# A change to a kernel

A Trainium2 kernel in raw Bass. Each change is traced through the code before it is run; then its result is given, and at the end why.

## The inputs

From the reference program:

~~~python
kernel_name = 'mk_conv_seq_d4_conv_nchw512_r2_7fae48'
~~~

The reference program's inputs, by name, type and shape:

~~~text
x: float32 [4, 256, 32, 32]
L0_conv_Wq: float32 [32, 256]
L0_conv_bq: float32 [32]
L0_conv_Wk: float32 [32, 256]
L0_conv_bk: float32 [32]
L0_conv_Wv: float32 [256, 256]
L0_conv_bv: float32 [256]
L0_conv_gamma: float32 [1]
L1_conv_gn_scale: float32 [256]
L1_conv_gn_bias: float32 [256]
L1_conv_wq: float32 [256, 256]
L1_conv_bq: float32 [256]
L1_conv_wk: float32 [256, 256]
L1_conv_bk: float32 [256]
L1_conv_wv: float32 [256, 256]
L1_conv_bv: float32 [256]
L1_conv_wo: float32 [256, 256]
L1_conv_bo: float32 [256]
L2_conv_ln1_g: float32 [256]
L2_conv_ln1_b: float32 [256]
L2_conv_wq: float32 [256, 256]
L2_conv_wkv: float32 [256, 64]
L2_conv_wo: float32 [256, 256]
L2_conv_ln2_g: float32 [256]
L2_conv_ln2_b: float32 [256]
L2_conv_ff_ln1_g: float32 [256]
L2_conv_ff_ln1_b: float32 [256]
L2_conv_ff_w1: float32 [256, 256]
L2_conv_ff_b1: float32 [256]
L2_conv_ff_ln2_g: float32 [256]
L2_conv_ff_ln2_b: float32 [256]
L2_conv_ff_w2: float32 [256, 256]
L2_conv_ff_b2: float32 [256]
L3_conv_norm_g: float32 [256]
L3_conv_norm_b: float32 [256]
L3_conv_wq: float32 [256, 256]
L3_conv_bq: float32 [256]
L3_conv_wk: float32 [256, 256]
L3_conv_bk: float32 [256]
L3_conv_wv: float32 [256, 256]
L3_conv_bv: float32 [256]
L3_conv_wo: float32 [256, 256]
L3_conv_bo: float32 [256]
~~~

## The kernel

This version passes the check below. Parts that the changes do not touch are left out, as marked.

~~~python
from contextlib import ExitStack
import concourse.bass as bass
from concourse import mybir
F32 = mybir.dt.float32
F32R = mybir.dt.float32r
BF16 = mybir.dt.bfloat16
ALU = mybir.AluOpType
ACT = mybir.ActivationFunctionType
AX_X = mybir.AxisListType.X
P = 128
B, C, N = 4, 256, 1024
CT = C // P
NT = N // P
HALF = 512
NB = N // HALF
TPH = HALF // P
# ... lines 17 to 19 left out
SLOTS = 4
ACC = 3
VECS = ["L0_bv", "L1_g", "L1_b", "L1_bq", "L1_bk", "L1_bv", "L1_bo", "L2_ln1_g", "L2_ln1_b",
# ... lines 23 to 29 stand in the diff
FEED_FORWARD = ("wo", "ln2b", "f1b", "ta", "w1", "f2b", "tg", "w2")
FILLS = ("xt", "xn", "q2", "kv", "vt", "wo", "ta", "w1", "tg", "w2")
LAG = 2
NORM_PIECES = 6
def attention_order(layer):
# ... lines 35 to 41 stand in the diff
            out.append(("s", i + 3))
        if TPH - 1 <= i < NT - 1:
            out.append(("o", 0, i - TPH + 1))
    if layer != "L1":
        out[-2:] = [out[-1], out[-2]]
    last = [("o", 1, i) for i in range(TPH)]
    if layer == "L1":
        last = [("xt", 0), last[0], last[1], ("xn", 0), last[2], ("q2", 0), last[3]]
# ... lines 50 to 53 left out
        hg, ib = blocks[k]
# ... lines 55 to 73 left out
    for k, (hg, ib) in enumerate(blocks):
# ... lines 75 to 100 left out
def ring_units():
    units = []
    last = [-1] * SLOTS
    def add(name, eng, held):
        s = min((s for s in range(SLOTS) if s != ACC or not held), key=lambda s: last[s])
        last[s] = len(units)
        units.append((name, eng, s, (0, 1)))
    def accumulated(name, eng, banks):
        last[ACC] = len(units)
        units.append((name, eng, ACC, banks))
    def attention(l):
        held = False
        for e in attention_order(l):
            held = held or e == ("s", NT - 2)
            if e[0] == "o":
                ct, j0 = divmod(e[2] * TPH, NT)
# ... lines 117 to 125 left out
    for l in ("L1", "L3"):
        if l == "L3":
            held = False
            for e in causal_schedule():
# ... lines 130 to 134 left out
                        accumulated(event_name(e), "act", (0, 1))
                        held = e[1] + 1 < len(causal_blocks())
# ... lines 137 to 144 stand in the diff
    kinds = ("q", "k", "v", "t", "xn", "kv", "ta")
    return [u[0] for u in units if u[0].split(".")[1].rstrip("0123456789") in kinds]
def build(nc, t):
# ... lines 148 to 166 left out
    H_PARTS = 5
# ... lines 168 to 176 left out
    with ExitStack() as ctx:
        def sem(name):
            return ctx.enter_context(nc.semaphore(name))
        top = [(nc.sbuf_base + 31) // 32 * 32]
        def region(kib):
            at = top[0]
            top[0] += kib * 1024
            return at
        def place(name, shape, at, dtype=F32):
# ... lines 186 to 189 left out
        def shared(name, shape, at, dtype=F32):
            return place(name, shape, at, dtype)[0]
        def sb(name, shape, dtype=F32):
            tensor, end = place(name, shape, top[0], dtype)
            top[0] = (end + 31) // 32 * 32
            return tensor
        def pair(name, shape, at=None):
            size = 4
            for d in shape[1:]:
                size *= d
            if at is None:
                return sb(f"{name}_hi", shape, F32R), sb(f"{name}_lo", shape, F32R)
# ... lines 202 to 212 stand in the diff
        probs = shared("probs", [P, 2, N], r_p)
        probsT = pair("probsT", [P, NB, NT, HALF], r_t)
        h_full = shared("h_full", [P, CT, N], r_p)
        y = shared("y", [P, CT, N], r_k + 8 * KIB)
        q2 = pair("q2", [P, HG, N], r_q)
        ks = shared("ks", [P, N], r_k, F32R)
        max_rows = shared("max_rows", [P, 2, HALF], r_k + 4 * KIB, F32R)
        max_cols = shared("max_cols", [P, 2, TPH, P], r_k + 8 * KIB)
        sums = shared("sums", [P, 2, HALF], r_k + 12 * KIB)
        heads_out = pair("heads_out", [P, HG, N], r_v)
# ... lines 223 to 232 left out
            return tensor
        raw_qk0 = raw("raw_qk0", [P, 2, CT, P])
# ... lines 235 to 250 stand in the diff
        wo2, ffw1, ffw2 = pair("wo2", [P, HG, C]), pair("ffw1", [P, CT, C]), pair("ffw2", [P, CT, C])
        bq2, bkv2 = sb("bq2", [P, HG]), sb("bkv2", [P, 1])
        bqk0 = sb("bqk0", [P, 2])
        gamma = sb("gamma", [P, 1])
        ln1_scaled = sb("ln1_scaled", [P, CT])
        vecs = sb("vecs", [P, len(VECS), CT])
        rows = sb("rows", [P, len(ROWS), C])
        consts = sb("consts", [P, 3, P])
        ones = sb("ones", [P, DH])
        half_neg = sb("half_neg", [P, 4])
# ... lines 261 to 266 stand in the diff
        gn_sq, gn_sc, gn_msc, gn_nb = (sb(f"gn_{s}", [P, CT]) for s in ("sq", "sc", "msc", "nb"))
        var_eps, rstd = sb("var_eps", [P, NORMS, 4]), sb("rstd", [P, NORMS, 4])
        ln_stats, ln_mv = sb("ln_stats", [P, NORMS, TPH, 6]), sb("ln_mv", [P, NORMS, TPH, 2])
# ... lines 270 to 277 left out
        ring = ctx.enter_context(nc.psum_tensor("ring", [P, SLOTS, 2, HALF], F32))
        acc = ring[:, ACC, :, :]
        weights_in = {l: sem(f"weights_in_{l}") for l in ("L0", "L1", "L2", "L3")}
# ... lines 281 to 284 left out
        y_free = sem("y_free")
        ring_filled = sem("ring_filled")
# ... lines 287 to 289 left out
        row_max_ready = sem("row_max_ready")
# ... lines 291 to 293 left out
        h_hi, h_lo = sem("h_hi"), sem("h_lo")
# ... lines 295 to 305 left out
        prep_hi = sem("prep_hi")
# ... lines 307 to 310 left out
        def slot(name):
            return ring[:, where[name][0], :, :]
        def flat(name):
            return slot(name).rearrange("p b n -> p (b n)")
        def wait_read(eng, b, name):
            e = reader[name]
            eng.wait_ge(act_read if e == "act" else dve_read, (b + 1) * total[e] + rank[name])
        def wait_filled(eng, b, name):
            eng.wait_ge(ring_filled, b * U + (number[name] + 1))
        def wait_hi(eng, b, name):
            eng.wait_ge(hi_ready, b * SPLITS + (half_no[name] + 1))
        def vec(name, ct):
            return vecs[:, VECS.index(name), ct:ct + 1]
# ... lines 324 to 328 left out
        ], "L1": [], "L2": [], "L3": []}
        LOADS["L0"].append((bqk0[:, :], t["L0_bqk"]))
        for i in range(2):
# ... lines 332 to 338 stand in the diff
        LOADS["L2"].append((rows[:, :, :], t["rows"].partition_broadcast(P)))
        def wait_loaded(eng, group):
            eng.wait_ge(weights_in[group], 16 * len(LOADS[group]))
        SPLIT = {"L0": [(raw_qk0[:, i, c, :], wqk0, (i, c), 1.0)
                        for i in range(2) for c in range(CT)] + [(raw_v0[:, c, :], wv0, (c,), gamma[:, 0:1])
                                                                  for c in range(CT)], "L2": []}
        for c in range(CT):
            SPLIT["L2"] += [(raw_q2[:, c, :], wq2, (c,), ln1_scaled[:, c:c + 1]),
                            (raw_kv2[:, c, :], wkv2, (c,), vec("L2_ln1_g", c)),
# ... lines 348 to 361 stand in the diff
            x_dram = t["x"].rearrange("b (c p) h w -> b p c (h w)", p=P)
            y_dram = t["out"].rearrange("b (c p) h w -> b p c (h w)", p=P)
# ... lines 364 to 368 left out
            sp.sem_inc(y_free, 1)
            def moves(b):
                for ib in range(NB):
                    sl = slice(ib * HALF, (ib + 1) * HALF)
                    wait_read(sp, b, event_name(("q2", ib)))
                    for a in range(4):
                        for g, src in enumerate((q2[0], q2[0], q2[1])):
                            sp.dma_start(qs[DH * g:DH * (g + 1), ib, a::4, :].bitcast(F32),
                                         src[DH * a:DH * (a + 1), :, sl].bitcast(F32)).then_inc(stack_in[ib][a // 2], 16)
# ... lines 378 to 382 left out
                for ib in range(NB):
                    wait_read(sp, b, f"L3.o{ib}{CT - 1}")
                    sl = slice(ib * HALF, (ib + 1) * HALF)
                    sp.dma_start(y_dram[b][:, :, sl], y[:, :, sl]).then_inc(y_out, 16)
                sp.wait_ge(y_out, b * (16 * NB) + 16 * NB)
                sp.sem_inc(y_free, 1)
            with sp.Fori(0, B - 1) as b:
                wait_read(sp, b, f"L0.o{NB - 1}{CT - 1}")
# ... lines 391 to 423 left out
        def _(pe):
            mm = nc.tensor.matmul
            PASSES = ((0, 0), (0, 1), (1, 0))
            def open_unit(b, name):
                s, banks = where[name]
                before = {}
                for bank in banks:
                    same = [i for i, u in enumerate(units) if u[2] == s and bank in u[3]]
                    earlier = [i for i in same if i < number[name]]
                    i, back = (earlier[-1], 0) if earlier else (same[-1], 1)
                    key = (units[i][1], back)
                    before[key] = max(before.get(key, i), i)
                for (_, back), i in before.items():
                    wait_read(pe, b - back if back else b, units[i][0])
                return slot(name)
            def product(out, terms, first=True, last=True):
                every = [(w[i], m[j]) for w, m in terms for i, j in PASSES]
                for n, (w, m) in enumerate(every):
                    ins = mm(out, w, m, start=first and n == 0, stop=last and n == len(every) - 1)
                return ins
            def output_products(l, out):
                wait_loaded(pe, l)
                for ci in range(CT):
                    for m in range(CT):
                        mm(out[:, ci, 0:C], raws[l, "wv"][:, m, ci * P:(ci + 1) * P], raws[l, "woT"][:, m, :],
# ... lines 449 to 456 stand in the diff
            wait_loaded(pe, "L2")
            out = ring[:, 1, 0, :]
# ... lines 459 to 471 left out
            def project(b, name, weights, src, sl):
                o = open_unit(b, name)
                for bank, w in enumerate(weights):
                    last = product(o[:, bank, :], [([w(i, c) for i in (0, 1)], [s[:, c, sl] for s in src])
                                                   for c in range(CT)])
                last.then_inc(ring_filled, 1)
            def token_project(b, name, src, w, t0, n=TPH):
                o = open_unit(b, name).rearrange("p b (s c) -> p (b s) c", c=C)
                for i in range(n):
                    sl = slice((t0 + i) * P, (t0 + i + 1) * P)
                    last = product(o[:, i, :], [([s[:, c, sl] for s in src], [u[:, c, :] for u in w])
                                                for c in range(CT)])
                last.then_inc(ring_filled, 1)
            def full_attention(b, l):
                def scores(ti):
                    o = open_unit(b, f"{l}.s{ti}")
                    ts = slice(ti * P, (ti + 1) * P)
                    for hf in range(NB):
                        keys = slice(hf * HALF, (hf + 1) * HALF)
# ... lines 491 to 497 stand in the diff
                    o = open_unit(b, f"{l}.t{ti}").rearrange("p b (s n) -> p (b s) n", n=P)
                    pe.wait_ge(probs_scaled, b * (3 * NT) + FULL_NO[l] * NT + ti + 1)
                    for j in range(NT):
                        last = nc.tensor.transpose(o[:, j, :], probs[:, ti % 2, j * P:(j + 1) * P], ident)
                    last.then_inc(ring_filled, 1)
                def values(ib, quarter):
                    ct, j0 = divmod(quarter * TPH, NT)
                    if j0 == 0:
                        open_unit(b, f"{l}.o{ib}{ct}")
                    last = product(acc[:, ct, :], [([s[:, j, ct * P:(ct + 1) * P] for s in vt],
                                                    [s[:, ib, j, :] for s in probsT])
                                                   for j in range(j0, j0 + TPH)],
# ... lines 510 to 526 stand in the diff
                        _, ib, quarter = e
                        if quarter == 0:
# ... lines 529 to 532 left out
            def token_half(hf):
                return slice(hf * HALF, (hf + 1) * HALF)
            def both(w):
                return [lambda i, c, ms=slice(m * P, (m + 1) * P): w[i][:, c, ms] for m in range(CT)]
            def group_normed(b, l):
# ... lines 538 to 540 left out
                mm(o[:, 0, 0:2 * CT], group_mean, gn_in[:, :, :].rearrange("p c s -> p (c s)"),
                   start=True, stop=True).then_inc(ring_filled, 1)
                pe.wait_ge(h_hi, b * H_PARTS + 2 * n)
# ... lines 544 to 549 left out
                pe.wait_ge(h_lo, b * H_PARTS + 2 * n)
                for m in range(CT):
                    for c in range(CT):
# ... lines 553 to 561 stand in the diff
                if kind not in FILLS:
                    return
                name = event_name(e)
                sl = token_half(hf)
                t0, n = PARTS[hf]
                at = (t0 % TPH) * P
                if kind == "xt":
                    wait_read(pe, b, f"L1.o{hf}{CT - 1}")
# ... lines 570 to 574 left out
                    last.then_inc(ring_filled, 1)
                elif kind in ("xn", "ta", "tg"):
                    if kind == "xn":
                        t0, n = hf * TPH, TPH
                    pe.wait_ge(ln_ready, b * len(ready) + ready.index(e) + 1)
# ... lines 580 to 582 left out
                            last = nc.tensor.transpose(o[:, c, i * P:(i + 1) * P], an[:, t0 + i, c * P:(c + 1) * P],
                                                       ident)
                    last.then_inc(ring_filled, 1)
                elif kind == "q2":
                    wait_read(pe, b, f"L2.xn{hf}")
                    project(b, name, both(wq2), h, sl)
                elif kind == "kv":
                    project(b, name, [lambda i, c: wkv2[i][:, c, :]], h, sl)
                elif kind == "vt":
                    wait_read(pe, b, f"L2.kv{hf}")
                    o = open_unit(b, name)
                    for i in range(TPH):
                        last = nc.tensor.transpose(o[:, 0, i * P:(i + 1) * P],
                                                   an[:, 2 * hf + i // 2, (i % 2) * P:(i % 2 + 1) * P], ident)
                    last.then_inc(ring_filled, 1)
# ... lines 598 to 603 left out
                elif kind == "w2":
# ... lines 605 to 615 left out
                    last.then_inc(ring_filled, 1)
            def causal_layer(b):
                for e in schedule:
# ... lines 619 to 625 left out
                    if e[0] == "max":
                        _, _, ti, _, lo, hi, two = e
# ... lines 628 to 639 left out
                        last.then_inc(ring_filled, 1)
                    elif e[0] == "shift":
# ... lines 642 to 645 left out
                        last.then_inc(ring_filled, 1)
                    elif e[0] == "exp":
# ... lines 648 to 658 left out
                        last.then_inc(ring_filled, 1)
                    else:
# ... lines 661 to 664 left out
                        if jt == 0:
                            open_unit(b, event_name(e))
                            if hg == 0:
                                wait_read(pe, b, f"L2.vt{ib}")
# ... lines 669 to 678 left out
                        if jt == last_jt:
                            last.then_inc(ring_filled, 1)
            with pe.Fori(0, B) as b:
                pe.wait_ge(h_lo, b * H_PARTS + 1)
                for i, name in enumerate(("L0.q", "L0.k")):
# ... lines 684 to 687 left out
                    last.then_inc(ring_filled, 1)
# ... lines 689 to 693 left out
        def _(act):
            A = nc.scalar.activation
            act.wait_ge(prep_vecs, 1)
            for l in SPLIT_ORDER:
                wait_loaded(act, l)
                for src, two, idx, g in SPLIT[l]:
                    A(part(two, 0, idx), src, ACT.Identity, scale=g).then_inc(prep_hi, 1)
# ... lines 701 to 707 stand in the diff
                wait_filled(act, b, name)
                A(dst, flat(name) if src is None else src, ACT.Identity, bias=bias,
                  scale=scale).then_inc(hi_ready, 1)
            def full_attention(b, l):
                def exp(ti):
                    act.wait_ge(row_max_ready, b * (3 * NT) + FULL_NO[l] * NT + ti + 1)
                    if ti >= 2:
                        wait_filled(act, b, f"{l}.t{ti - 2}")
                    A(probs[:, ti % 2, :], flat(f"{l}.s{ti}"), ACT.Exp, bias=neg_max[:, ti:ti + 1],
                      accum_out=row_sum[:, ti:ti + 1]).then_inc(act_read, 1)
                def turned(ti):
                    ts = slice((ti % TPH) * P, (ti % TPH + 1) * P)
# ... lines 720 to 735 stand in the diff
                        exp(ti + 2)
            def pair_hi(b, name, dst, bias):
                wait_filled(act, b, name)
                for m in range(CT):
                    last = A(dst(m), slot(name)[:, m, :], ACT.Identity, bias=bias(m))
                last.then_inc(hi_ready, 1)
            def token_half(hf):
# ... lines 743 to 750 stand in the diff
                for hf in range(NB):
                    for c in range(CT):
                        last = A(h[0][:, c, token_half(hf)], x[:, c, token_half(hf)], ACT.Identity,
# ... lines 754 to 761 stand in the diff
                if kind not in FILLS:
                    return
                name = event_name(e)
                sl = token_half(hf)
                t0, n = PARTS[hf]
                tokens = slice(t0 * P, (t0 + n) * P)
                cols = slice((t0 % TPH) * P, (t0 % TPH + n) * P)
                if kind == "xt":
                    wait_filled(act, b, name)
                    nc.scalar.copy(xs[:, hf * TPH:(hf + 1) * TPH, :].rearrange("p t c -> p (t c)"),
                                   flat(name)).then_inc(act_read, 1)
                elif kind == "xn":
                    hi(b, name, h[0][:, :, sl], slot(name))
                elif kind == "ta":
                    hi(b, name, hn[0][:, :, cols], slot(name)[:, :, 0:n * P])
                elif kind == "q2":
                    pair_hi(b, name, lambda m: q2[0][:, m, sl], lambda m: bq2[:, m:m + 1])
                elif kind == "kv":
# ... lines 780 to 783 left out
                elif kind == "tg":
                    wait_filled(act, b, name)
                    for c in range(CT):
                        last = A(gelu[:, c, tokens], slot(name)[:, c, 0:n * P], ACT.Gelu,
                                 scale=vec("L2_f2_g", c), bias=vec("L2_f2_b", c))
# ... lines 789 to 794 left out
            def causal_layer(b):
                for e in schedule:
                    if len(e) == 2 and e[0] != "shift":
                        stage(b, e)
                    elif e[0] == "shift":
                        wait_filled(act, b, event_name(e))
                        nc.scalar.copy(max_rows[:, e[1] % 2, :], slot(event_name(e))[:, 0, :]).then_inc(act_read, 1)
# ... lines 802 to 808 left out
                    elif e[0] == "values" and e[2] == TPH * (blocks[e[1]][1] + 1) - 1:
# ... lines 810 to 813 left out
                        nc.scalar.copy(sums[:, 0:banks, :], acc[:, 0:banks, :]).then_inc(act_read, 1)
            act.wait_ge(x_in, 16)
            nc.scalar.copy(h[0][:, :, :], xin[:, :, :]).then_inc(h_hi, 1)
            with act.Fori(0, B) as b:
# ... lines 818 to 826 left out
                wait_filled(act, b, f"L3.o0{CT - 1}")
                act.wait_ge(x_in, b * 16 + 32)
                nc.scalar.copy(h[0][:, :, :], xin[:, :, :]).then_inc(h_hi, 1)
        @block.vector
        def _(dve):
            steps = [0]
            v = nc.vector
            def then(b, ins):
                steps[0] += 1
                ins.then_inc(dve_step, 1)
                dve.wait_ge(dve_step, b * DVE_STEPS + steps[0])
            def f32(ap):
                return ap.bitcast(F32)
            wait_loaded(dve, "L0")
            for c in range(CT):
                v.tensor_copy(f1b_wide[:, c, :], vec("L2_f1_b", c).broadcast_to([P, P]))
            v.tensor_copy(mask[:, 0, :], ident)
# ... lines 844 to 851 stand in the diff
            count = 0
            for l in SPLIT_ORDER:
                for src, two, idx, g in SPLIT[l]:
                    count += 1
                    dve.wait_ge(prep_hi, count)
                    v.scalar_tensor_tensor(out=part(two, 1, idx), in0=src, scalar=g, in1=f32(part(two, 0, idx)),
                                           op0=ALU.mult, op1=ALU.subtract)
                if l in OUTPUT_PRODUCT:
                    count += 1
                    o = ring[:, OUTPUT_PRODUCT[l][1], :, :]
# ... lines 862 to 868 stand in the diff
            v.tensor_copy(bkv2[:, :], o[:, 2:3])
            v.tensor_tensor(rows[:, 2, :], rows[:, 2, :], o[:, C:2 * C], ALU.add).then_inc(prep_done, 1)
# ... lines 871 to 873 left out
            def lo(b, name, dst, hi, src=None, bias=None, signal=True):
                wait_hi(dve, b, name)
                src = flat(name) if src is None else src
                if bias is None:
                    ins = v.tensor_tensor(dst, src, f32(hi), ALU.subtract)
                else:
                    ins = v.scalar_tensor_tensor(out=dst, in0=src, scalar=bias, in1=f32(hi), op0=ALU.add,
                                                 op1=ALU.subtract)
                if signal:
                    ins.then_inc(dve_read, 1)
            def pair_lo(b, name, dst, hi, bias):
                wait_hi(dve, b, name)
                for m in range(CT):
                    ins = v.scalar_tensor_tensor(out=dst(m), in0=slot(name)[:, m, :], scalar=bias(m), in1=f32(hi(m)),
                                                 op0=ALU.add, op1=ALU.subtract)
                ins.then_inc(dve_read, 1)
            def token_half(hf):
                return slice(hf * HALF, (hf + 1) * HALF)
            def queries_lo(b, l, hf):
# ... lines 893 to 908 stand in the diff
                    v.tensor_scalar(probs[:, ti % 2, :], probs[:, ti % 2, :], row_inv[:, ti:ti + 1],
                                    None, ALU.mult).then_inc(probs_scaled, 1)
                def turned(ti):
                    ts = slice((ti % TPH) * P, (ti % TPH + 1) * P)
                    ap = [s[:, ti // TPH, :, ts] for s in probsT]
                    lo(b, f"{l}.t{ti}", ap[1], ap[0], slot(f"{l}.t{ti}").rearrange("p b (s n) -> p (b s) n", n=P))
                def residual(ib, ct):
                    sl = slice(ib * HALF, (ib + 1) * HALF)
                    wait_filled(dve, b, f"{l}.o{ib}{ct}")
                    v.scalar_tensor_tensor(out=dst[:, ct, sl], in0=acc[:, ct, :], scalar=bias(ct),
                                           in1=base[:, ct, sl], op0=ALU.add, op1=ALU.add).then_inc(dve_read, 1)
                    if l == "L0":
                        wait_read(dve, b, f"{l}.o{ib}{ct}")
                        ins = v.bn_stats(gn_stats[:, ct, ib, :], dst[:, ct, sl])
# ... lines 923 to 944 stand in the diff
                    residual(0, 1)
                    turned(NT - 1)
# ... lines 947 to 958 left out
            def group_normed(b, l, dst):
# ... lines 960 to 968 left out
                v.tensor_tensor(gn_in[:, :, 1], gn_sq[:, :], var, ALU.add).then_inc(gn_in_ready, 1)
                wait_filled(dve, b, f"{l}.gn")
                v.tensor_copy(gn_out[:, :, :].rearrange("p c s -> p (c s)"),
                              slot(f"{l}.gn")[:, 0, 0:2 * CT]).then_inc(dve_read, 1)
# ... lines 973 to 975 left out
                v.scalar_tensor_tensor(out=var_eps[:, r, 0:CT], in0=gsq, scalar=EPS_GN, in1=gn_sq[:, :],
                                       op0=ALU.add, op1=ALU.subtract).then_inc(var_ready, 1)
# ... lines 978 to 980 left out
                v.tensor_tensor(gn_nb[:, :], vecs[:, VECS.index(f"{l}_b"), :], gn_msc[:, :],
                                ALU.subtract).then_inc(gn_coef_ready, 1)
                dve.wait_ge(gn_coef_ready, b * 2 + n)
                for hf in range(NB):
                    sl = token_half(hf)
                    for c in range(CT):
                        ins = v.tensor_scalar(h_full[:, c, sl], x[:, c, sl], gn_sc[:, c:c + 1], gn_nb[:, c:c + 1],
                                              ALU.mult, ALU.add)
                    then(b, ins)
                    dve.wait_ge(h_hi, b * H_PARTS + 2 * n + hf)
                    v.tensor_tensor(h[1][:, :, sl], h_full[:, :, sl], f32(h[0][:, :, sl]),
                                    ALU.subtract).then_inc(h_lo, 1)
# ... lines 993 to 1000 stand in the diff
                for i in range(n):
                    ins = v.bn_stats(ln_stats[:, r, i, :], src[:, t0 + i, :])
                then(b, ins)
# ... lines 1004 to 1007 left out
                v.tensor_scalar(var_eps[:, r, 0:n], ln_mv[:, r, 0:n, 1], EPS_LN, None, ALU.add).then_inc(var_ready, 1)
                if gain is not None:
                    for i in range(n):
                        ins = v.scalar_tensor_tensor(out=dst[:, t0 + i, :], in0=src[:, t0 + i, :],
# ... lines 1012 to 1014 left out
            def norm_end(b, name, src, t0, n, dst, shift=None):
                r = norm_no[name]
                dve.wait_ge(rstd_ready, b * NORMS + r + 1)
                for i in range(n):
# ... lines 1019 to 1021 left out
                    else:
                        ins = v.scalar_tensor_tensor(out=dst[:, t0 + i, :], in0=src[:, t0 + i, :],
# ... lines 1024 to 1028 left out
            def stage(b, e):
                kind, hf = e
                name = event_name(e)
                sl = token_half(hf)
                t0, n = PARTS[hf]
                ts = slice(t0, t0 + n)
# ... lines 1035 to 1038 left out
                if kind == "xt":
                    if hf == 0:
                        v.memset(ks[3 * DH:3 * DH + 2, :].bitcast(F32), 1.0).then_inc(one_rows, 1)
                    wait_read(dve, b, name)
                    norm_start(b, f"L2.ln1.{hf}", xs, hf * TPH, TPH)
                    norm_end(b, f"L2.ln1.{hf}", xs, hf * TPH, TPH, an)
                elif kind == "xn":
                    lo(b, name, h[1][:, :, sl], h[0][:, :, sl], slot(name))
                elif kind == "q2":
                    pair_lo(b, name, lambda m: q2[1][:, m, sl], lambda m: q2[0][:, m, sl],
                            lambda m: bq2[:, m:m + 1])
                elif kind == "kv":
                    kv = slot(name)[:, 0, :]
# ... lines 1052 to 1057 left out
                elif kind == "wo":
                    wait_filled(dve, b, name)
                    v.tensor_tensor(xs[:, ts, :], tiles, xs[:, ts, :], ALU.add).then_inc(dve_read, 1)
# ... lines 1061 to 1069 left out
                elif kind == "w1":
                    wait_filled(dve, b, name)
                    v.tensor_tensor(an[:, ts, :], tiles, rows[:, 2, :].unsqueeze(1).broadcast_to([P, n, C]),
                                    ALU.add).then_inc(dve_read, 1)
# ... lines 1074 to 1077 left out
                elif kind == "tg":
                    wait_read(dve, b, name)
                    then(b, v.tensor_copy(act2[0][:, :, cols], gelu[:, :, tokens]))
                    v.tensor_tensor(act2[1][:, :, cols], gelu[:, :, tokens], f32(act2[0][:, :, cols]),
                                    ALU.subtract).then_inc(act2_ready, 1)
# ... lines 1083 to 1089 left out
            def causal_layer(b):
                for e in schedule:
                    if len(e) == 2 and e[0] != "shift":
                        stage(b, e)
                    elif e[0] == "max":
# ... lines 1095 to 1101 left out
                        v.tensor_reduce(cols if ti < TPH else parts[:, ch, :], slot(name)[:, :, 0:n], AX_X,
                                        ALU.max, negate=True).then_inc(dve_read, 1)
                        if ch == 1:
                            wait_read(dve, b, name)
                            ins = v.tensor_tensor(cols, parts[:, 0, :], parts[:, 1, :], ALU.min)
                            if i == TPH - 1 and two == 1:
                                then(b, ins)
                        if e == last_max[kk]:
# ... lines 1110 to 1113 left out
                            v.tensor_tensor(max_cols[:, s, :, 1:P:DH], cmax[:, s, :, :], f32(cmax_hi[:, s, :, :]),
                                            ALU.subtract).then_inc(max_ready, 1)
                    elif e[0] == "norm":
                        _, kk, piece = e
                        hg, ib = blocks[kk]
                        sl = token_half(ib)
# ... lines 1120 to 1131 left out
                        else:
# ... lines 1133 to 1136 left out
                            v.tensor_tensor(heads_out[1][:, hg, to], sums[:, 0, cs], f32(heads_out[0][:, hg, to]),
                                            ALU.subtract).then_inc(out_ready, 1)
            def split_input(arrived, nth):
                dve.wait_ge(x_in, arrived)
                dve.wait_ge(h_hi, nth)
                v.tensor_tensor(h[1][:, :, :], xin[:, :, :], f32(h[0][:, :, :]), ALU.subtract).then_inc(h_lo, 1)
# ... lines 1143 to 1154 left out
def kernel(**inputs):
# ... lines 1156 to 1166 left out
        _np.eye(P, dtype=_np.float32),
# ... lines 1168 to 1170 left out
    arrays = {
# ... lines 1172 to 1180 left out
        "L2_wkv": _np.concatenate([i["L2_conv_wkv"][:, :DH]] * 3 + [i["L2_conv_wkv"][:, DH:]], axis=1),
        "L2_wo": i["L2_conv_wo"],
# ... lines 1183 to 1190 stand in the diff
    nc = _bacc.Bacc("TRN2", target_bir_lowering=False, num_devices=1)
    tensors = {n[:-5]: nc.dram_tensor(n, a.shape, _mybir.dt.from_np(a.dtype), kind="ExternalInput").ap()
               for n, a in arrays.items()}
# ... lines 1194 to 1197 left out
~~~

## The check

Each version is built for the chip and then run in the instruction-level simulator with its race detector on. The run must end, and the outputs must be finite and agree with the reference within bounds. A version can fail by a data race, a semaphore race, a deadlock, NaN or inf, wrong values, a read of memory that it has not written, or a refusal by the build. The simulator fills memory that was never written with NaN and refuses most reads of bytes that still belong to an earlier tile. The race detector takes semaphore waits and drains, with what follows from them, as order. Queue order serves between TensorE's matmuls and transposes, except in the row-tile case below; on another engine it does not order a compute instruction's write after an earlier compute instruction's read, whatever the distance. It also counts as data races, when nothing orders them, two engines on one PSUM bank and 32-partition quadrant, reads included; two matmuls from different row tiles of one tiling mode into one bank and quadrant; and two Pool instructions in which different Q7 cores both read or both write the same 16 partitions, the cores being counted from each operand's start partition. A wait on an engine's compute instruction covers its earlier compute instructions. Most reads of SBUF or PSUM bytes last written under another tensor's name are refused, padding included.

## Change 1, to the kernel above

~~~diff
--- before.py
+++ after.py
@@ -23,7 +23,7 @@
         "L2_f1_g", "L2_f1_b", "L2_f2_g", "L2_f2_b", "L2_b2", "L3_g", "L3_b", "L3_bq", "L3_bk",
         "L3_bv", "L3_bo"]
 ROWS = ["ln2_g", "ln2_b", "ff_b1"]
-DVE_STEPS = 101
+DVE_STEPS = 117
 def causal_blocks():
     return [(0, 0), (1, 0), (0, 1), (1, 1)]
 PARTS = [(0, 4), (4, 2), (6, 2)]
@@ -35,7 +35,7 @@
     if layer == "L0":
         out = [("v", 0), ("s", 0), ("s", 1), ("s", 2), ("v", 1)]
     else:
-        out = [("q", 1), ("s", 0), ("s", 1), ("v", 0), ("s", 2), ("v", 1)]
+        out = [("v", 0), ("v", 1), ("s", 0), ("s", 1), ("q", 1), ("v", 2), ("s", 2), ("v", 3)]
     for i in range(NT):
         out.append(("t", i))
         if i + 3 < NT:
@@ -137,8 +137,7 @@
                 else:
                     add(event_name(e), "act" if e[0] in ("xt", "shift", "exp", "tg", "w2") else "dve", held)
         add(f"{l}.gn", "dve", False)
-        for u in ("q0", "k0", "k1"):
-            add(f"{l}.{u}", "dve", False)
+        add(f"{l}.q0", "dve", False)
         attention(l)
     return units
 def split_units(units):
@@ -202,11 +201,11 @@
             return shared(f"{name}_hi", shape, at, F32R), shared(f"{name}_lo", shape, at + size, F32R)
         KIB = 1024
         r_xin, r_x, r_q, r_k, r_v = region(8), region(8), region(16), region(16), region(16)
-        r_p, r_t, r_s = region(8), region(64), region(8)
+        r_p, r_t, r_s, r_h = region(8), region(64), region(8), region(16)
         xin = shared("xin", [P, CT, N], r_xin)
         x = shared("x", [P, CT, N], r_x)
-        h = pair("h", [P, CT, N], r_t)
-        q, k = pair("q", [P, CT, N], r_q), pair("k", [P, CT, N], r_k)
+        h = pair("h", [P, CT, N], r_h)
+        q = pair("q", [P, CT, N], r_q)
         qs0 = shared("qs0", [P, N], r_q, F32R)
         ks0 = shared("ks0", [P, N], r_k, F32R)
         vt = pair("vt", [P, NT, C], r_v)
@@ -235,16 +234,16 @@
         raw_v0 = raw("raw_v0", [P, CT, C])
         raws = {}
         for l in ("L1", "L3"):
-            for w in ("wqT", "wkT", "wv", "woT"):
+            for w in ("wq", "wk", "wv", "woT"):
                 raws[l, w] = raw(f"raw_{l}_{w}", [P, CT, C])
         raw_q2, raw_kv2 = raw("raw_q2", [P, CT, C]), raw("raw_kv2", [P, CT, P])
         raw_o2, raw_w1, raw_w2 = raw("raw_o2", [P, HG, C]), raw("raw_w1", [P, CT, C]), raw("raw_w2", [P, CT, C])
         f1b_wide = raw("f1b_wide", [P, CT, P])
         wqk0, wv0 = pair("wqk0", [P, 2, CT, P]), pair("wv0", [P, CT, C])
-        wq, wk, wvo, bqs, bvo = {}, {}, {}, {}, {}
+        wq, wvo, bqs, bvo = {}, {}, {}, {}
         for l in ("L1", "L3"):
-            wq[l], wk[l] = pair(f"{l}_wq", [P, CT, C]), pair(f"{l}_wk", [P, CT, C])
-            wvo[l] = pair(f"{l}_wvo", [P, CT, C])
+            wq[l] = pair(f"{l}_wqk", [P, CT, C])
+            wvo[l] = pair(f"{l}_wvo", [P, CT, C + 2])
             bqs[l] = sb(f"{l}_bqs", [P, CT])
             bvo[l] = sb(f"{l}_bvo", [P, CT])
         wq2, wkv2 = pair("wq2", [P, CT, C]), pair("wkv2", [P, CT, P])
@@ -261,6 +260,8 @@
         mask = sb("mask", [P, 2, P], BF16)
         ident, group_mean, causal = consts[:, 0, :], consts[:, 1, :], consts[:, 2, :]
         v2 = sb("v2", [P, NT, DH])
+        key_bias = sb("key_bias", [P, NT])
+        shift_max = sb("shift_max", [P, NT])
         neg_max, row_sum, row_inv = sb("neg_max", [P, NT]), sb("row_sum", [P, NT]), sb("row_inv", [P, NT])
         gn_stats = sb("gn_stats", [P, CT, 2 * NB, 6])
         gn_mv, gn_in, gn_out = sb("gn_mv", [P, CT, 2]), sb("gn_in", [P, CT, 2]), sb("gn_out", [P, CT, 2])
@@ -332,7 +333,7 @@
             LOADS["L0"].append((raw_qk0[:, i, :, :], t["L0_WqkT"][i].rearrange("(c p) o -> p c o", p=P)))
         LOADS["L2"].append((raw_kv2[:, :, :], t["L2_wkv"].rearrange("(c p) o -> p c o", p=P)))
         for l in ("L1", "L3"):
-            for w in ("wv", "woT", "wqT", "wkT"):
+            for w in ("wv", "woT", "wq", "wk"):
                 LOADS[l].append((raws[l, w][:, :, :], t[f"{l}_{w}"].rearrange("(c p) o -> p c o", p=P)))
         for dst, w in ((raw_q2, "wq"), (raw_w1, "w1"), (raw_o2, "wo"), (raw_w2, "w2")):
             LOADS["L2"].append((dst[:, :, :], t[f"L2_{w}"].rearrange("(c p) o -> p c o", p=P)))
@@ -348,14 +349,15 @@
                             (raw_o2[:, c, :], wo2, (c,), 1.0),
                             (raw_w1[:, c, :], ffw1, (c,), vec("L2_f1_g", c)),
                             (raw_w2[:, c, :], ffw2, (c,), 1.0)]
-        for l in ("L1", "L3"):
-            SPLIT[l] = [(raws[l, "wqT"][:, c, :], wq[l], (c,), C ** -0.5) for c in range(CT)]
-            SPLIT[l] += [(raws[l, "wkT"][:, c, :], wk[l], (c,), 1.0) for c in range(CT)]
+        SPLIT["L1"], SPLIT["L3"] = [], []
         def part(two, which, idx):
             ap = two[which]
             return ap[:, idx[0], idx[1], :] if len(idx) == 2 else ap[:, idx[0], :]
         SPLIT_ORDER = ("L0", "L1", "L2", "L3")
         OUTPUT_PRODUCT = {"L1": (1, ACC), "L3": (3, 0)}
+        QK_BANK = {"L1": 0, "L3": 1}
+        def qk_product(l):
+            return ring[:, 2, QK_BANK[l], :].rearrange("p (c o) -> p c o", o=C)
         block = ctx.enter_context(nc.Block())
         @block.sync
         def _(sp):
@@ -449,8 +451,19 @@
                            start=m == 0, stop=m == CT - 1)
                 for co in range(CT):
                     for m in range(CT):
-                        last = mm(out[:, co, C:C + 1], raws[l, "woT"][:, m, co * P:(co + 1) * P],
-                                  vec(f"{l}_bv", m), start=m == 0, stop=m == CT - 1)
+                        mm(out[:, co, C:C + 1], raws[l, "woT"][:, m, co * P:(co + 1) * P],
+                           vec(f"{l}_bv", m), start=m == 0, stop=m == CT - 1)
+                    for m in range(CT):
+                        mm(out[:, co, C + 1:C + 2], raws[l, "wk"][:, m, co * P:(co + 1) * P],
+                           vec(f"{l}_bq", m), start=m == 0, stop=m == CT - 1)
+                    for m in range(CT):
+                        mm(out[:, co, C + 2:C + 3], raws[l, "wq"][:, m, co * P:(co + 1) * P],
+                           vec(f"{l}_bk", m), start=m == 0, stop=m == CT - 1)
+                out = qk_product(l)
+                for ci in range(CT):
+                    for m in range(CT):
+                        last = mm(out[:, ci, :], raws[l, "wq"][:, m, ci * P:(ci + 1) * P], raws[l, "wk"][:, m, :],
+                                  start=m == 0, stop=m == CT - 1)
                 last.then_inc(prep_mm, 1)
             wait_loaded(pe, "L0")
             output_products("L1", acc)
@@ -491,7 +504,7 @@
                         if l == "L0":
                             last = mm(o[:, hf, :], qs0[0:3 * DH, ts], ks0[0:3 * DH, keys], start=True, stop=True)
                         else:
-                            last = product(o[:, hf, :], [([s[:, c, ts] for s in q], [s[:, c, keys] for s in k])
+                            last = product(o[:, hf, :], [([s[:, c, ts] for s in q], [s[:, c, keys] for s in h])
                                                          for c in range(CT)])
                     last.then_inc(ring_filled, 1)
                 def turn(ti):
@@ -510,17 +523,28 @@
                                    first=j0 == 0, last=j0 + TPH == NT)
                     if j0 + TPH == NT:
                         last.then_inc(ring_filled, 1)
+                def keyed_values(i):
+                    o = open_unit(b, f"{l}.v{i}")
+                    for n in range(2):
+                        ts = slice((2 * i + n) * P, (2 * i + n + 1) * P)
+                        last = product(o[:, n, 0:C + 2], [([s[:, c, ts] for s in h], [u[:, c, :] for u in wvo[l]])
+                                                          for c in range(CT)])
+                    last.then_inc(ring_filled, 1)
                 for e in attention_order(l):
                     if e[0] == "s":
                         if e[1] == 0:
-                            wait_read(pe, b, "L0.k" if l == "L0" else f"{l}.k1")
+                            wait_read(pe, b, "L0.k" if l == "L0" else f"{l}.q0")
+                            if l != "L0":
+                                pe.wait_ge(h_lo, b * H_PARTS + 2 * (1 if l == "L1" else 2) + 1)
                         if e[1] == TPH and l != "L0":
                             wait_read(pe, b, f"{l}.q1")
                         scores(e[1])
                     elif e[0] == "q":
                         project(b, f"{l}.q1", both(wq[l]), h, token_half(1))
+                    elif e[0] == "v" and l == "L0":
+                        token_project(b, f"{l}.v{e[1]}", h, wv0, e[1] * TPH)
                     elif e[0] == "v":
-                        token_project(b, f"{l}.v{e[1]}", h, wv0 if l == "L0" else wvo[l], e[1] * TPH)
+                        keyed_values(e[1])
                     elif e[0] == "t":
                         turn(e[1])
                     elif e[0] == "o":
@@ -553,9 +577,6 @@
                         last = mm(o[:, m, :], wq[l][0][:, c, m * P:(m + 1) * P], h[1][:, c, token_half(0)],
                                   start=False, stop=c == CT - 1)
                 last.then_inc(ring_filled, 1)
-                project(b, f"{l}.k0", both(wk[l]), h, token_half(0))
-                pe.wait_ge(h_lo, b * H_PARTS + 2 * n + 1)
-                project(b, f"{l}.k1", both(wk[l]), h, token_half(1))
                 full_attention(b, l)
             def stage(b, e):
                 kind, hf = e
@@ -701,7 +722,10 @@
                 if l in OUTPUT_PRODUCT:
                     n, slot_no = OUTPUT_PRODUCT[l]
                     act.wait_ge(prep_mm, n)
-                    nc.scalar.copy(wvo[l][0][:, :, :], ring[:, slot_no, :, 0:C]).then_inc(prep_hi, 1)
+                    nc.scalar.copy(wvo[l][0][:, :, 0:C], ring[:, slot_no, :, 0:C]).then_inc(prep_hi, 1)
+                    A(wvo[l][0][:, :, C:C + 2], ring[:, slot_no, :, C + 2:C + 3].broadcast_to([P, CT, 2]), ACT.Identity,
+                      scale=C ** -0.5).then_inc(prep_hi, 1)
+                    A(wq[l][0][:, :, :], qk_product(l), ACT.Identity, scale=C ** -0.5).then_inc(prep_hi, 1)
             act.wait_ge(prep_done, 1)
             nc.scalar.copy(idle_act[:, :], gamma[:, :]).then_inc(act_read, total["act"])
             def hi(b, name, dst, src=None, bias=0.0, scale=1.0):
@@ -720,16 +744,21 @@
                     hi(b, f"{l}.t{ti}", probsT[0][:, ti // TPH, :, ts],
                        slot(f"{l}.t{ti}").rearrange("p b (s n) -> p (b s) n", n=P))
                 def values_hi(i):
-                    hi(b, f"{l}.v{i}", vt[0][:, i * TPH:(i + 1) * TPH, :].rearrange("p t c -> p (t c)"))
+                    if l == "L0":
+                        hi(b, f"{l}.v{i}", vt[0][:, i * TPH:(i + 1) * TPH, :].rearrange("p t c -> p (t c)"))
+                    else:
+                        hi(b, f"{l}.v{i}", vt[0][:, 2 * i:2 * i + 2, :], slot(f"{l}.v{i}")[:, :, 0:C])
+                values_hi(0)
+                if l != "L0":
+                    values_hi(1)
+                exp(0)
+                exp(1)
                 if l == "L0":
-                    values_hi(0)
+                    values_hi(1)
                 else:
                     queries_hi(b, l, 1)
-                exp(0)
-                exp(1)
-                if l != "L0":
-                    values_hi(0)
-                values_hi(1)
+                    values_hi(2)
+                    values_hi(3)
                 for ti in range(NT):
                     turned(ti)
                     if ti + 2 < NT:
@@ -743,8 +772,6 @@
                 return slice(hf * HALF, (hf + 1) * HALF)
             def queries_hi(b, l, hf):
                 pair_hi(b, f"{l}.q{hf}", lambda m: q[0][:, m, token_half(hf)], lambda m: bqs[l][:, m:m + 1])
-            def keys_hi(b, l, hf):
-                pair_hi(b, f"{l}.k{hf}", lambda m: k[0][:, m, token_half(hf)], lambda m: vec(f"{l}_bk", m))
             def group_normed(b, l):
                 n = 1 if l == "L1" else 2
                 act.wait_ge(gn_coef_ready, b * 2 + n)
@@ -754,8 +781,6 @@
                                  scale=gn_sc[:, c:c + 1], bias=gn_nb[:, c:c + 1])
                     last.then_inc(h_hi, 1)
                 queries_hi(b, l, 0)
-                keys_hi(b, l, 0)
-                keys_hi(b, l, 1)
                 full_attention(b, l)
             def stage(b, e):
                 kind, hf = e
@@ -844,8 +869,6 @@
             v.tensor_copy(mask[:, 1, :], causal)
             bv0 = vecs[:, VECS.index("L0_bv"), :]
             v.tensor_scalar(bv0, bv0, gamma[:, 0:1], None, ALU.mult)
-            for l in ("L1", "L3"):
-                v.tensor_scalar(bqs[l][:, :], vecs[:, VECS.index(f"{l}_bq"), :], C ** -0.5, None, ALU.mult)
             v.tensor_scalar(ln1_scaled[:, :], vecs[:, VECS.index("L2_ln1_g"), :], DH ** -0.5, None,
                             ALU.mult).then_inc(prep_vecs, 1)
             dve.wait_ge(prep_vecs, 1)
@@ -862,7 +885,16 @@
                     dve.wait_ge(prep_hi, count)
                     v.tensor_tensor(bvo[l][:, :], o[:, :, C:C + 1].rearrange("p c o -> p (c o)"),
                                     vecs[:, VECS.index(f"{l}_bo"), :], ALU.add)
-                    v.tensor_tensor(wvo[l][1][:, :, :], o[:, :, 0:C], f32(wvo[l][0][:, :, :]), ALU.subtract)
+                    v.tensor_scalar(bqs[l][:, :], o[:, :, C + 1:C + 2].rearrange("p c o -> p (c o)"), C ** -0.5, None,
+                                    ALU.mult)
+                    v.tensor_tensor(wvo[l][1][:, :, 0:C], o[:, :, 0:C], f32(wvo[l][0][:, :, 0:C]), ALU.subtract)
+                    count += 2
+                    dve.wait_ge(prep_hi, count)
+                    v.scalar_tensor_tensor(out=wvo[l][1][:, :, C:C + 2], in0=o[:, :, C + 2:C + 3].broadcast_to([P, CT, 2]),
+                                           scalar=C ** -0.5, in1=f32(wvo[l][0][:, :, C:C + 2]), op0=ALU.mult,
+                                           op1=ALU.subtract)
+                    v.scalar_tensor_tensor(out=wq[l][1][:, :, :], in0=qk_product(l), scalar=C ** -0.5,
+                                           in1=f32(wq[l][0][:, :, :]), op0=ALU.mult, op1=ALU.subtract)
             dve.wait_ge(prep_mm, 3)
             o = ring[:, 1, 0, :]
             v.tensor_scalar(bq2[:, :], o[:, 0:HG], DH ** -0.5, None, ALU.mult)
@@ -893,16 +925,18 @@
                 sl = token_half(hf)
                 pair_lo(b, f"{l}.q{hf}", lambda m: q[1][:, m, sl], lambda m: q[0][:, m, sl],
                         lambda m: bqs[l][:, m:m + 1])
-            def keys_lo(b, l, hf):
-                sl = token_half(hf)
-                pair_lo(b, f"{l}.k{hf}", lambda m: k[1][:, m, sl], lambda m: k[0][:, m, sl],
-                        lambda m: vec(f"{l}_bk", m))
             def full_attention(b, l, base, bias, dst):
                 first = b * (3 * NT) + FULL_NO[l] * NT
                 def row_max(ti):
                     wait_filled(dve, b, f"{l}.s{ti}")
-                    v.tensor_reduce(neg_max[:, ti:ti + 1], flat(f"{l}.s{ti}"), AX_X, ALU.max,
-                                    negate=True).then_inc(row_max_ready, 1)
+                    if l == "L0":
+                        v.tensor_reduce(neg_max[:, ti:ti + 1], flat(f"{l}.s{ti}"), AX_X, ALU.max,
+                                        negate=True).then_inc(row_max_ready, 1)
+                        return
+                    then(b, v.tensor_reduce(shift_max[:, ti:ti + 1], flat(f"{l}.s{ti}"), AX_X, ALU.max, negate=True))
+                    v.scalar_tensor_tensor(out=neg_max[:, ti:ti + 1], in0=shift_max[:, ti:ti + 1],
+                                           scalar=key_bias[:, ti:ti + 1], in1=key_bias[:, ti:ti + 1],
+                                           op0=ALU.subtract, op1=ALU.add).then_inc(row_max_ready, 1)
                 def scale(ti):
                     wait_read(dve, b, f"{l}.s{ti}")
                     then(b, v.reciprocal(row_inv[:, ti:ti + 1], row_sum[:, ti:ti + 1]))
@@ -923,22 +957,32 @@
                         if ib == NB - 1 and ct == CT - 1:
                             then(b, ins)
                 def values_lo(i):
-                    ap = [s[:, i * TPH:(i + 1) * TPH, :].rearrange("p t c -> p (t c)") for s in vt]
-                    lo(b, f"{l}.v{i}", ap[1], ap[0])
+                    if l == "L0":
+                        ap = [s[:, i * TPH:(i + 1) * TPH, :].rearrange("p t c -> p (t c)") for s in vt]
+                        lo(b, f"{l}.v{i}", ap[1], ap[0])
+                        return
+                    o = slot(f"{l}.v{i}")
+                    wait_filled(dve, b, f"{l}.v{i}")
+                    v.tensor_copy(key_bias[:, 2 * i:2 * i + 2], o[:, :, C:C + 1].rearrange("p t o -> p (t o)"))
+                    lo(b, f"{l}.v{i}", vt[1][:, 2 * i:2 * i + 2, :], vt[0][:, 2 * i:2 * i + 2, :], o[:, :, 0:C])
                 if l != "L0":
-                    queries_lo(b, l, 1)
+                    values_lo(0)
+                    values_lo(1)
                 row_max(0)
                 row_max(1)
                 for ti in range(NT):
                     scale(ti)
                     if ti:
                         turned(ti - 1)
+                    elif l == "L0":
+                        values_lo(0)
                     else:
-                        values_lo(0)
+                        queries_lo(b, l, 1)
+                        values_lo(2)
                     if ti + 2 < NT:
                         row_max(ti + 2)
                     if ti == 0:
-                        values_lo(1)
+                        values_lo(1 if l == "L0" else 3)
                     if ti == TPH + 1:
                         residual(0, 0)
                 if l == "L1":
@@ -993,8 +1037,6 @@
                 queries_lo(b, l, 0)
                 if l == "L1":
                     dve.wait_ge(y_free, b + 1)
-                keys_lo(b, l, 0)
-                keys_lo(b, l, 1)
                 full_attention(b, l, x, lambda ct: bvo[l][:, ct:ct + 1], dst)
             def norm_start(b, name, src, t0, n, dst=None, gain=None):
                 r = norm_no[name]
@@ -1183,8 +1225,8 @@
         "L2_w1": i["L2_conv_ff_w1"], "L2_w2": i["L2_conv_ff_w2"],
     }
     for l in ("L1", "L3"):
-        arrays[f"{l}_wqT"] = i[f"{l}_conv_wq"].T
-        arrays[f"{l}_wkT"] = i[f"{l}_conv_wk"].T
+        arrays[f"{l}_wq"] = i[f"{l}_conv_wq"]
+        arrays[f"{l}_wk"] = i[f"{l}_conv_wk"]
         arrays[f"{l}_wv"] = i[f"{l}_conv_wv"]
         arrays[f"{l}_woT"] = i[f"{l}_conv_wo"].T
     arrays = {f"{n}_dram": _np.ascontiguousarray(a) for n, a in arrays.items()}
~~~

### Trace

1. Hunks, in order.
- `DVE_STEPS` goes from 101 to 117.
- `attention_order` for L1/L3 starts with v0, v1, s0, s1, q1, v2, s2, v3. The units k0 and k1 leave the ring.
- New region `r_h` (16 KiB) holds `h`; the `k` pair is dropped.
- Raw weights become untransposed `wq`, `wk`. The pairs `wk` go; `wvo` is [P, CT, C + 2]; `wq` now holds a product.
- New `key_bias`, `shift_max`, [P, NT] each.
- `SPLIT["L1"]` and `SPLIT["L3"]` become empty; `qk_product` is slot 2, bank 0 (L1) or 1 (L3).
- PE preparation adds columns C+1 and C+2 in the output-product slot, and the product in slot 2.
- Scores use `h` as keys; `keyed_values` fills four units.
- ACT preparation goes from one to three `prep_hi` increments per layer. `values_hi` is regrouped, `keys_hi` removed.
- DVE preparation computes `bqs` and the low part of `wq` from the products and adds the extra `wvo` columns. `row_max` and `values_lo` change, `keys_lo` is removed.
- Host arrays lose their `.T` for wq and wk.

2. Does `DVE_STEPS` match? `then` is new in `row_max` for `l != "L0"`: 8 tiles in each of two layers, 16 per trip. 101 + 16 = 117. The removed key blocks call `pair_lo`, which contains no `then`. Closed.

3. Is the algebra right? With raw `wq` as [out, in], `mm(out[:, ci, :], raws[l, "wq"][:, m, ci*P:...], raws[l, "wk"][:, m, :])` gives M = WqᵀWk, rows indexed by Wq's input. Projection with `w[i][:, c, ms]` as stationary gives Mᵀh, scaled by C ** -0.5 in the ACT evacuation. Column C+1 is Wkᵀbq, scaled into `bqs`. The score q'·h then carries everything except the terms constant along a query's row. Those are the Wqᵀbk·h value and a constant, and softmax removes both. `row_max` subtracts and adds the same `key_bias`, so `neg_max` stays the negated maximum up to rounding. Values close.

4. Are the accumulation groups sound? In `output_products` each column group runs m = 0 with start and m = 1 with stop before the next start in that bank. The Trainium skill's PSUM page says `first_mm` clears the bits over the bank, not the data, so finished neighbours survive. In slot 2, ci = 0 finishes before ci = 1 starts. L1 uses bank 0 and L3 bank 1, so PE writing L3's product does not touch the bank ACT reads for L1. The other printed preparation targets are slots 3, 0 and slot 1 bank 0. Closed.

5. Preparation on ACT against DVE. ACT, for L1, slot_no = ACC = 3:
`act.wait_ge(prep_mm, n)`
`nc.scalar.copy(wvo[l][0][:, :, 0:C], ring[:, slot_no, :, 0:C]).then_inc(prep_hi, 1)`
`A(wvo[l][0][:, :, C:C + 2], ring[:, slot_no, :, C + 2:C + 3].broadcast_to(...)...).then_inc(prep_hi, 1)`
`A(wq[l][0][:, :, :], qk_product(l), ...).then_inc(prep_hi, 1)`.
`SPLIT["L0"]` has 4 + 2 = 6 entries, so the three ACT instructions take `prep_hi` to 7, 8 and 9.

DVE for L1: `count += 1` makes 7, then `dve.wait_ge(prep_hi, count)` with 7. It next reads `o[:, :, C:C + 1]` for `bvo`, `o[:, :, C + 1:C + 2]` for `bqs`, and `o[:, :, 0:C]` for the low part of `wvo`. All three are in slot 3, banks 0 and 1, on 128 partitions. Only afterwards come `count += 2` and the wait for 9.

6. Is anything between ACT's second instruction and DVE's first reads? At `prep_hi` = 7 DVE is released. ACT's second instruction has no wait, and it reads slot 3, banks 0 and 1, column C+2, on all partitions. DVE's wait for 7 covers ACT's first copy only. ACT waits on no DVE semaphore between its three instructions. So the ACT read of column 258 and the DVE reads of columns 256, 257 and 0 to 255 are unordered, in the same banks and all four quadrants. Disjoint columns do not help: the PSUM page says collisions go by bank and quadrant, with ScalarE-read against VectorE-read included. The check counts this as a data race too.

L3 repeats it on slot 0. ACT's third instruction reads slot 2, where DVE reads only after the second wait, so that part is ordered. The second DVE group, after count 9, follows all ACT reads of this layer; ACT's later reads are of other banks. The fault is confined to the first group.

7. Is `key_bias` ordered before its reads? The copy in `values_lo(0)` precedes `row_max(0)`, whose `then` waits for a later DVE instruction and so covers the copy. `values_lo(1)` precedes tile 2; `values_lo(2)` and `values_lo(3)` come at ti = 0, before tiles 4 and 6. `shift_max` is waited for by `then`. Closed.

8. Does the new order deadlock? ACT's split order is v0, v1, q1, v2, v3, t0, and the PE fills in that relative order. DVE takes `row_max(2)` between v2 and v3, and s2 is filled before v3. exp(2) follows `turned(0)`; t0 needs one slot whose reader has passed, and the readers of v0 to v2 and s0, s1 all run before that. No cycle appears. The PE waits `h_lo` at 2n + 1 before s0, which covers both halves of `h` as keys. v0 and v1 use tokens 0 to 511, the first half.

9. Space. Regions are 160 KiB = 163840 bytes. The weight pairs are 43072, of which `wvo` is 8256. `vecs`, `rows`, `consts`, `ones`, `mask` and `v2` add 6432, reaching 213344, with small tensors beyond that. The SBUF page gives about 208 KiB (212992) usable after the DMA scratch. The total is above that figure, but `place` and several allocations are left out, and whether the builder enforces the limit at these hand-given addresses is not visible. A refusal remains possible and would come first, but the printed lines do not settle it.

10. Operands: `keyed_values` writes 258 columns within one 512-column bank. The DVE instructions added take at most one PSUM tensor (`in0`) with SBUF `in1`; `qk_product` with `wq` hi is legal. Closed.

11. Weighing. The unordered ACT and DVE reads of slot 3's banks during preparation follow from the printed waits and need no left-out line. A build refusal for space is the competing outcome, resting on an unseen allocator. The forecast is a data race through a PSUM bank conflict between ACT's read of column C+2 and DVE's reads for `bvo`, `bqs` and `wvo`.

Verdict before the run: it fails with a data race (chance of passing: 6 in 100).

### Result

The version was refused by the build.

~~~text
AssertionError: SBUF tensor v2_133 at offset=229216 size=1024 overflows SBUF (230240 > 229376)
  line 1237, in kernel: build(nc, tensors)
  line 262, in build: v2 = sb("v2", [P, NT, DH])
  line 192, in sb: tensor, end = place(name, shape, top[0], dtype)
  line 188, in place: return nc.alloc_sbuf_tensor_at(name, shape, dtype, offset=at), at + size
~~~

## Trying a fix

`v2` at 229216 needs 1024 bytes, ending at 230240, past 229376. `region(16)` for `r_h` adds 16384 bytes; dropping both `wk` pairs returns 8192, and the padded `wvo` pairs add 128. More tensors follow. A repair must return several KiB while normalized keys outlive the first `probsT` writes. Layers L1 and L3 no longer store `k` in `r_k`, so a second pair fits there; `h` returns to `r_t` for L0 and L2. Its low half shares bytes with `y`, so the `y_free` wait must precede that write. Two further faults are mended: step 6's unordered reads, and the same slip in `values_lo`, whose `key_bias` copy waits only for the fill while ACT's `values_hi` reads those banks.

~~~diff
--- before.py
+++ after.py
@@ -202,8 +202,8 @@
         KIB = 1024
         r_xin, r_x, r_q, r_k, r_v = region(8), region(8), region(16), region(16), region(16)
-        r_p, r_t, r_s, r_h = region(8), region(64), region(8), region(16)
+        r_p, r_t, r_s = region(8), region(64), region(8)
         xin = shared("xin", [P, CT, N], r_xin)
         x = shared("x", [P, CT, N], r_x)
-        h = pair("h", [P, CT, N], r_h)
+        h, normed = pair("h", [P, CT, N], r_t), pair("normed", [P, CT, N], r_k)
         q = pair("q", [P, CT, N], r_q)
         qs0 = shared("qs0", [P, N], r_q, F32R)
@@ -505,5 +505,5 @@
                             last = mm(o[:, hf, :], qs0[0:3 * DH, ts], ks0[0:3 * DH, keys], start=True, stop=True)
                         else:
-                            last = product(o[:, hf, :], [([s[:, c, ts] for s in q], [s[:, c, keys] for s in h])
+                            last = product(o[:, hf, :], [([s[:, c, ts] for s in q], [s[:, c, keys] for s in normed])
                                                          for c in range(CT)])
                     last.then_inc(ring_filled, 1)
@@ -528,5 +528,5 @@
                     for n in range(2):
                         ts = slice((2 * i + n) * P, (2 * i + n + 1) * P)
-                        last = product(o[:, n, 0:C + 2], [([s[:, c, ts] for s in h], [u[:, c, :] for u in wvo[l]])
+                        last = product(o[:, n, 0:C + 2], [([s[:, c, ts] for s in normed], [u[:, c, :] for u in wvo[l]])
                                                           for c in range(CT)])
                     last.then_inc(ring_filled, 1)
@@ -541,5 +541,5 @@
                         scores(e[1])
                     elif e[0] == "q":
-                        project(b, f"{l}.q1", both(wq[l]), h, token_half(1))
+                        project(b, f"{l}.q1", both(wq[l]), normed, token_half(1))
                     elif e[0] == "v" and l == "L0":
                         token_project(b, f"{l}.v{e[1]}", h, wv0, e[1] * TPH)
@@ -560,4 +560,5 @@
                 return [lambda i, c, ms=slice(m * P, (m + 1) * P): w[i][:, c, ms] for m in range(CT)]
             def group_normed(b, l):
+                h = normed
                 n = 1 if l == "L1" else 2
                 pe.wait_ge(gn_in_ready, b * 2 + n)
@@ -774,4 +775,5 @@
                 pair_hi(b, f"{l}.q{hf}", lambda m: q[0][:, m, token_half(hf)], lambda m: bqs[l][:, m:m + 1])
             def group_normed(b, l):
+                h = normed
                 n = 1 if l == "L1" else 2
                 act.wait_ge(gn_coef_ready, b * 2 + n)
@@ -881,5 +883,5 @@
                                            op0=ALU.mult, op1=ALU.subtract)
                 if l in OUTPUT_PRODUCT:
-                    count += 1
+                    count += 3
                     o = ring[:, OUTPUT_PRODUCT[l][1], :, :]
                     dve.wait_ge(prep_hi, count)
@@ -889,6 +891,4 @@
                                     ALU.mult)
                     v.tensor_tensor(wvo[l][1][:, :, 0:C], o[:, :, 0:C], f32(wvo[l][0][:, :, 0:C]), ALU.subtract)
-                    count += 2
-                    dve.wait_ge(prep_hi, count)
                     v.scalar_tensor_tensor(out=wvo[l][1][:, :, C:C + 2], in0=o[:, :, C + 2:C + 3].broadcast_to([P, CT, 2]),
                                            scalar=C ** -0.5, in1=f32(wvo[l][0][:, :, C:C + 2]), op0=ALU.mult,
@@ -963,5 +963,5 @@
                         return
                     o = slot(f"{l}.v{i}")
-                    wait_filled(dve, b, f"{l}.v{i}")
+                    wait_hi(dve, b, f"{l}.v{i}")
                     v.tensor_copy(key_bias[:, 2 * i:2 * i + 2], o[:, :, C:C + 1].rearrange("p t o -> p (t o)"))
                     lo(b, f"{l}.v{i}", vt[1][:, 2 * i:2 * i + 2, :], vt[0][:, 2 * i:2 * i + 2, :], o[:, :, 0:C])
@@ -1002,4 +1002,5 @@
                 residual(1, 1)
             def group_normed(b, l, dst):
+                h = normed
                 n = 1 if l == "L1" else 2
                 r = norm_no[f"{l}.gn"]
@@ -1026,4 +1027,6 @@
                                 ALU.subtract).then_inc(gn_coef_ready, 1)
                 dve.wait_ge(gn_coef_ready, b * 2 + n)
+                if l == "L1":
+                    dve.wait_ge(y_free, b + 1)
                 for hf in range(NB):
                     sl = token_half(hf)
@@ -1036,6 +1039,4 @@
                                     ALU.subtract).then_inc(h_lo, 1)
                 queries_lo(b, l, 0)
-                if l == "L1":
-                    dve.wait_ge(y_free, b + 1)
                 full_attention(b, l, x, lambda ct: bvo[l][:, ct:ct + 1], dst)
             def norm_start(b, name, src, t0, n, dst=None, gain=None):
~~~

`v2` moves down 16384 bytes to 212832, below its address before change 1, so the space fault closes. The L3 write of `y` follows `row_max(7)`, hence the last scores' reads of `normed`. The count of three covers all ACT preparation reads, and `wait_hi` orders the bias copy. The local name `h` also redirects left-out lines of `group_normed`. Remaining risks are overlaps in those lines and a third fault that the refusal hid; a pass is more likely than not. Chance of passing: 77 in 100.

The patched version passed the check.

The run confirms that the patched version builds and passes; it was not run on a chip. The patch cures the overflow by reusing `r_k`. The low half that shares bytes with `y` is that of `normed`, not of the `h` that returns to `r_t`. In L1 the DVE wait for `y_free` now stands before the writes of `h_full` and of that low half, instead of before `full_attention`. `count += 3` also waits for ACT's slot 2 read, more than step 6 needs. No run tested either bank hunk alone, so neither is proven. The printed lines show no other place to mend.

## Why change 1 failed

A tensor at a hand-given address must end within its SBUF partition, 224 KiB on trn2 by the Trainium skill's SBUF page. Before change 1, `h` needed no room of its own: it shared `r_t` with `probsT`, whose writes came after its last reads, and by the sum `v2` ended at 221920. Keys read through `s7` outlive the first `probsT` writes, which is why sharing `r_t` no longer serves them. The build refuses the failing version, so no program exists and nothing reaches a chip.

The trace in hindsight. Step 9 went wrong. Its partial sum, 163840 + 43072 + 6432 = 213344, recounts correctly and already exceeds 212992 by 352, with small tensors and padding still to add. It then wrote "the printed lines do not settle it", and step 11 ranked a race first. Yet `top` starts at `nc.sbuf_base`, the SBUF page reserves 16 KiB of 224, and a total that exceeds the rest cannot be placed. The message fits: 230240 − 213344 = 16896, likely a start of 16512 (not printed) plus 384, which the small tensors and padding in the printed lines make up.

The race of steps 5 and 6 never came to a run: the build refused the failing version, and the patched version already waits for all three of ACT's increments. The code supports it.

For `key_bias`, step 7 checked only the order of its write and its reads. It missed that `wait_filled` let DVE's `tensor_copy` read column C while ACT's `values_hi` reads the same banks. By the check's rule that is the same kind of conflict, also not run. The patched version uses `wait_hi` there.

Step 1 also miscounts `prep_hi`: the four `SPLIT` entries of L1 and L3 each raised it too, so ACT preparation goes from five increments per layer to three, and only the output-product part goes from one to three.

To carry over. When a change adds SBUF bytes, sum the bytes from `nc.sbuf_base` and compare with the partition size before looking for races. If a lower bound already exceeds the space, a build refusal comes first, and a region freed by a deleted tensor is one place to look for room.
